# A change to a kernel

A Trainium2 kernel in Tile for eight cores. Each change is traced through the code before it is run; then its result is given, and at the end why.

## The inputs

From the reference program:

~~~python
kernel_name = 'mk_recurrent_d1_jaxref_r8_e7a584'
_drawn_inputs = setup_float32
def setup_float32(seed: int=0):
    np.random.seed(seed)
    _w = jnp.asarray
    def _L0_attn_setup():
        import jax, jax.numpy as jnp
        import numpy as np
        DIM = 512
        N_HEADS = 32
        HEAD_DIM = DIM // N_HEADS
        key = jax.random.key(0)
        k0, k1, k2, k3, k4 = jax.random.split(key, 5)
        B, T = (2, 256)
        x = jax.random.normal(k0, (B, T, DIM), dtype=jnp.float32)
        s = 1.0 / np.sqrt(DIM)
        wq = jax.random.normal(k1, (DIM, DIM), dtype=jnp.float32) * s
        wk = jax.random.normal(k2, (DIM, HEAD_DIM), dtype=jnp.float32) * s
        wv = jax.random.normal(k3, (DIM, HEAD_DIM), dtype=jnp.float32) * s
        wo = jax.random.normal(k4, (DIM, DIM), dtype=jnp.float32) * s
        return {'x': x, 'wq': wq, 'wk': wk, 'wv': wv, 'wo': wo}
    _L0_attn_in = _L0_attn_setup()
    def _L0_ffn_setup():
        import jax, jax.numpy as jnp
        import numpy as np
        THRESHOLD = 3.0
        def _ste_quant_rows(a):
            scale = jnp.max(jnp.abs(a), axis=-1, keepdims=True) / 127.0
            scale = jnp.maximum(scale, 1e-08)
            q = jnp.clip(jnp.round(a / scale), -127.0, 127.0) * scale
            return a + jax.lax.stop_gradient(q - a)
        def _linear8bit(x, W, b):
            col_max = jnp.max(jnp.abs(x), axis=tuple(range(x.ndim - 1)))
            outlier = col_max > THRESHOLD
            x_in = jnp.where(outlier, 0.0, x)
            x_out = jnp.where(outlier, x, 0.0)
            y = _ste_quant_rows(x_in) @ _ste_quant_rows(W).T
            y = y + x_out @ W.T + b
            return y
        key = jax.random.key(0)
        k1, k2, k3, k4, k5 = jax.random.split(key, 5)
        dim1, dim2 = (512, 2048)
        x = jax.random.normal(k1, (4, 256, dim1), dtype=jnp.float32)
        W1 = jax.random.normal(k2, (dim2, dim1), dtype=jnp.float32) * 0.02
        b1 = jax.random.normal(k3, (dim2,), dtype=jnp.float32) * 0.01
        W2 = jax.random.normal(k4, (dim1, dim2), dtype=jnp.float32) * 0.02
        b2 = jax.random.normal(k5, (dim1,), dtype=jnp.float32) * 0.01
        return {'x': x, 'W1': W1, 'b1': b1, 'W2': W2, 'b2': b2}
    _L0_ffn_in = _L0_ffn_setup()
    _d = {'L0_attn_x': _L0_attn_in['x'], 'L0_attn_wq': _L0_attn_in['wq'], 'L0_attn_wk': _L0_attn_in['wk'], 'L0_attn_wv': _L0_attn_in['wv'], 'L0_attn_wo': _L0_attn_in['wo'], 'L0_ffn_W1': _L0_ffn_in['W1'], 'L0_ffn_b1': _L0_ffn_in['b1'], 'L0_ffn_W2': _L0_ffn_in['W2'], 'L0_ffn_b2': _L0_ffn_in['b2']}
    _x0 = _d['L0_attn_x']
    _d['L0_attn_x'] = jax.random.normal(jax.random.fold_in(jax.random.key(0), 1), (4, 512, 512), dtype=_x0.dtype)
    del _x0
    return _d
def setup_float32(seed=0):
    import zlib
    import numpy as np
    out = dict(_drawn_inputs(seed))
    spreads = {}
    factors = {'L0_ffn_b1': 64.0, 'L0_ffn_b2': 62.185}
    for name, (base, spread) in spreads.items():
        noise = np.random.default_rng([zlib.crc32(name.encode()), seed]).standard_normal(out[name].shape)
        drawn = base * np.exp(spread * noise) if base else spread * noise
        out[name] = jnp.asarray(drawn.astype(out[name].dtype))
    for name, factor in factors.items():
        out[name] = (out[name] * factor).astype(out[name].dtype)
    return out
def setup_inputs():
    return {k: jnp.asarray(v).astype(jnp.bfloat16) for k, v in setup_float32(0).items()}
~~~

## The kernel

This version passes the check below. Parts that the changes do not touch are left out, as marked.

~~~python
from concourse import mybir
import concourse.bass as bass
from concourse.libnrt import ArmIdentity
from concourse.replica_groups import get_cc_xor_peer_info
ACT = mybir.ActivationFunctionType
OP = mybir.AluOpType
AX = mybir.AxisListType
BF = mybir.dt.bfloat16
F32 = mybir.dt.float32
I16 = mybir.dt.int16
MAGIC = 12582912.0
G8 = [list(range(8))]
def input_shard_spec():
    return {
        "L0_attn_x": (("core_a", "core_b"), None, None),
        "L0_ffn_W1": (("core_a", "core_b", "hbm"), None),
        "L0_ffn_W2": (("core_a", "core_b", "hbm"), None),
    }
def arrivals(arm):
    return sum(get_cc_xor_peer_info(arm.logical + r, r, node_id_4=arm.node_id_4).peer_dma_mask.bit_count()
               for r in range(1, 8))
def kernel(tc, ins, outs):
# ... lines 23 to 33 left out
    pid = nc.partition_id()
    par = pid % 2
    E = mybir.EngineType
# ... lines 37 to 44 left out
    ):
        xsrc = x_d.rearrange("o (h j s) c -> (o j) h s c", h=2, s=2)
        xt = wp.tile([128, 2, 2, 512], BF, name="xt")
        for h in range(2):
            nc.sync.dma_start(out=xt[:, h], in_=xsrc[:, h])
        w1 = wp.tile([128, 2, 512], BF, name="w1")
        nc.sync.dma_start(out=w1[:], in_=w1_d.rearrange("(t p) c -> p t c", p=128))
        wq = wp.tile([128, 4, 512], BF, name="wq")
        nc.sync.dma_start(out=wq[:], in_=wq_d.rearrange("(t p) d -> p t d", p=128))
        wkv = wp.tile([128, 4, 2, 16], BF, name="wkv")
        nc.sync.dma_start(out=wkv[:, :, 0], in_=wk_d.rearrange("(t p) d -> p t d", p=128))
        nc.sync.dma_start(out=wkv[:, :, 1], in_=wv_d.rearrange("(t p) d -> p t d", p=128))
        w2 = wp.tile([128, 1024], BF, name="w2")
        nc.sync.dma_start(out=w2[:], in_=w2_d.rearrange("o (h i) -> (o h) i", h=2))
        b1row = cp.tile([128, 2048], BF, name="b1row")
        wo = wp.tile([128, 4, 512], BF, name="wo")
        b2bc = cp.tile([128, 512], BF, name="b2bc")
        cm1 = wp.tile([128, 4], F32, name="cm1")
        cm1a = wp.tile([128, 8, 4], F32, name="cm1a")
        cm2 = wp.tile([128, 16], F32, name="cm2")
        cm2a = wp.tile([128, 8, 16], F32, name="cm2a")
        w1s = [wp.tile([128, 4, 128], BF, name=f"w1s{i}") for i in range(2)]
        w1a = [wp.tile([128, 8, 4, 128], BF, name=f"w1a{i}") for i in range(2)]
        w2s = wp.tile([128, 64, 16], BF, name="w2s")
        w2a = wp.tile([128, 8, 64, 16], BF, name="w2a")
        oa = [wp.tile([128, 8, 512], BF, name=f"oa{i}") for i in range(2)]
        shared = [cm1a[:], cm2a[:], w1a[0][:], w1a[1][:], w2a[:], oa[0][:], oa[1][:]]
        with (
            tc.collective(replica_groups=G8, shared_outs=shared, sems=7) as cc,
            tc.manual_schedule(engines={E.PE, E.DVE, E.Activation, E.Pool}),
        ):
            def gather(i, dst, src, pat):
                inc = cc.remote_dma_broadcast_einops(dst, src, remote_sem=cc.sems[i], repeat=pat)
                cc.wait_inc(cc.sems[i], inc, acquire=[dst])
            eps = cp.tile([128, 1], F32, name="eps")
            nc.vector.memset(eps[:], 1e-5)
            one1 = cp.tile([1, 1], F32, name="one1")
            nc.vector.memset(one1[:], 1.0)
            mhalf = cp.tile([128, 2], F32, name="mhalf")
            nc.vector.memset(mhalf[:], -0.5)
            magic = cp.tile([128, 1], F32, name="magic")
            nc.vector.memset(magic[:], MAGIC)
            nc.vector.memset(b1row[:].bitcast(F32), 0.0)
            zz = cp.tile([128, 512], BF, name="zz")
            nc.gpsimd.memset(zz[:].bitcast(F32), 0.0)
            pwarm = psS.tile([128, 512], F32, name="pwarm", tag="s")
            def keep_warm(n):
                for _ in range(n):
                    nc.tensor.matmul(pwarm[:], lhsT=zz[:, 0:128], rhs=zz[:], start=True, stop=True)
            nc.sync.dma_start(out=b1row[0:1, :], in_=b1_d[None, :])
            nc.sync.dma_start(out=wo[:], in_=wo_d.rearrange("(t p) d -> p t d", p=128))
            nc.sync.dma_start(out=b2bc[:], in_=b2_d[None, :].to_broadcast([128, 512]))
            warm = cp.tile([128, 1], F32, name="warm")
            nc.scalar.activation(warm[:], eps[:], ACT.Sqrt)
            idf = cp.tile([128, 128], F32, name="idf")
# ... lines 100 to 102 left out
            wkp = wp.tile([128, 4, 4, 32], BF, name="wkp")
            nc.vector.memset(wkp[:], 0.0)
            vz = wp.tile([128, 4, 48], BF, name="vz")
            nc.vector.memset(vz[:], 0.0)
            idb = cp.tile([128, 128], BF, name="idb")
            nidb = cp.tile([128, 128], BF, name="nidb")
            nc.vector.tensor_copy(idb[:], idf[:])
            nc.vector.tensor_scalar(out=nidb[:], in0=idf[:], scalar1=-1.0, scalar2=None, op0=OP.mult)
            mk2 = cp.tile([128, 2, 64], BF, name="mk2")
# ... lines 112 to 117 left out
            mk = cp.tile([128, 64], BF, name="mk")
            onesb = cp.tile([128, 256], BF, name="onesb")
            nc.gpsimd.memset(onesb[:], 1.0)
            oz = cp.tile([128, 64], BF, name="oz")
            nc.gpsimd.memset(oz[:], 0.0)
            nc.gpsimd.memset(oz[:, 31:32], 1.0)
            oz0 = cp.tile([128, 32], BF, name="oz0")
            nc.gpsimd.memset(oz0[:], 1.0)
            nc.gpsimd.memset(oz0[:, 1:8], 0.0)
            wqp = wp.tile([128, 4, 8, 4, 32], BF, name="wqp")
            nc.gpsimd.memset(wqp[:].bitcast(F32), 0.0)
            sel = cp.tile([128, 4, 4, 2, 16], BF, name="sel")
            r16 = cp.tile([128, 1], F32, name="r16")
# ... lines 131 to 134 left out
            xn = wp.tile([128, 2, 2, 512], BF, name="xn")
            xT = wp.tile([128, 4, 4, 2, 64], BF, name="xT")
            def own(ct):
                return xT[:, ct, :, 0, :]
            tps = {}
            def tokens(s, h):
                return xt[:, h, bass.ds(par if s == 0 else 1 - par, 1), :].rearrange("p s c -> p (s c)")
            def stats(s, h, mv):
                st = wp.tile([128, 6], F32, name=f"st{s}{h}")
                nc.vector.bn_stats(out=st[:], in_=tokens(s, h))
                nc.vector.bn_aggr(out=mv, in_=st[:])
            def transposes(s, h):
                tp = psM.tile([128, 4, 128], BF, name="tp", tag="m")
                tps[s, h] = tp
                for ct in range(4):
                    nc.tensor.transpose(tp[:, ct], xn[:, s, h, ct * 128:(ct + 1) * 128], idb[:])
            def untranspose(s, h):
                nc.scalar.copy(xT[:, :, 2 * h:2 * h + 2, s, :], tps[s, h][:].rearrange("p c (b j) -> p c b j", b=2))
            def row_scale(mx, n, tag):
                sc = wp.tile([n, mx.shape[1]], F32, name=f"sc{tag}")
                iv = wp.tile([n, mx.shape[1]], F32, name=f"iv{tag}")
                nc.vector.tensor_scalar(out=sc[:], in0=mx, scalar1=1.0 / 127.0, scalar2=1e-8, op0=OP.mult, op1=OP.max)
                nc.vector.reciprocal(iv[:], sc[:])
                return sc, iv
            def quant(eng, dst, src, sc, iv, tag, width):
                y = wp.tile([128, width], F32, name=f"y{tag}", tag=f"y{width}")
                eng.tensor_scalar(out=y[:], in0=src, scalar1=iv, scalar2=MAGIC, op0=OP.mult, op1=OP.add)
                eng.tensor_scalar(out=dst, in0=y[:], scalar1=-MAGIC, scalar2=sc, op0=OP.add, op1=OP.mult)
            w1T = wp.tile([128, 2, 4, 128], BF, name="w1T")
            mxw1 = [wp.tile([128, 1], F32, name=f"mxw1{t}") for t in range(2)]
            mv0 = [wp.tile([128, 2], F32, name=f"mv0{h}") for h in range(2)]
            rs0 = [wp.tile([128, 1], F32, name=f"rs0{h}") for h in range(2)]
            q1 = wp.tile([128, 2, 512], BF, name="q1")
            yw1 = wp.tile([128, 2, 512], F32, name="yw1", tag="y4")
            kT = wp.tile([128, 4, 128], BF, name="kT")
            qT = wp.tile([128, 8, 256], BF, name="qT")
            def w1_max(t):
                nc.vector.tensor_reduce(out=mxw1[t][:], in_=w1[:, t], op=OP.max, axis=AX.X, apply_absolute_value=True)
            def normalise(h):
                nc.vector.reciprocal(rs0[h][:], rs0[h][:])
                nc.vector.tensor_scalar(out=xn[:, 0, h], in0=tokens(0, h), scalar1=mv0[h][:, 0:1], scalar2=rs0[h][:],
                                        op0=OP.subtract, op1=OP.mult)
            def w1_transposes(t):
                tp = psO.tile([128, 4, 128], BF, name="tpw", tag="od"[t])
                for ct in range(4):
                    nc.tensor.transpose(tp[:, ct], w1[:, t, ct * 128:(ct + 1) * 128], idb[:])
                return tp
            def w1_delta(t):
                pd = [psO.tile([128, 2, 128], F32, name="pd", tag=tag) for tag in "od"]
                for ct in range(4):
                    c = slice(ct * 128, (ct + 1) * 128)
                    o = pd[ct // 2][:, ct % 2]
                    nc.tensor.matmul(o, lhsT=q1[:, t, c], rhs=idb[:], start=True, stop=False)
                    nc.tensor.matmul(o, lhsT=w1[:, t, c], rhs=nidb[:], start=False, stop=True)
                return pd
            def w1_mix(t, pd):
                dw = wp.tile([128, 2, 128], BF, name=f"dw{t}")
                for ct in range(2):
                    nc.scalar.mul(dw[:, ct], pd[1][:, ct], non1[:, 2 + ct:3 + ct])
                    nc.vector.scalar_tensor_tensor(out=w1s[t][:, ct], in0=pd[0][:, ct], scalar=non1[:, ct:ct + 1],
                                                   in1=w1T[:, t, ct], op0=OP.mult, op1=OP.add)
                return dw
            def round1(eng, dst, src, iv):
                eng.tensor_scalar(out=dst, in0=src, scalar1=iv, scalar2=MAGIC, op0=OP.mult, op1=OP.add)
            def round2(eng, dst, src, sc):
                eng.tensor_scalar(out=dst, in0=src, scalar1=-MAGIC, scalar2=sc, op0=OP.add, op1=OP.mult)
            def q_weights(ct, e):
                src = wq[:, ct].rearrange("p (n e d) -> p n e d", e=2, d=16)[:, :, e]
                (nc.scalar.copy if e else nc.gpsimd.tensor_copy)(
                    wqp[:, ct, 4 * e:4 * e + 4, :, 0:16].rearrange("p g i d -> p (g i) d"), src)
            pqs = {}
            def q_group(g2):
                if g2 % 2 == 0:
                    pqs[g2 // 2] = psS.tile([128, 2, 2, 256], F32, name="pq", tag="s")
                for k in range(2):
                    for ct in range(4):
                        nc.tensor.matmul(pqs[g2 // 2][:, k, g2 % 2], lhsT=wqp[:, ct, 4 * k + g2].rearrange("p i d -> p (i d)"),
                                         rhs=own(ct), start=ct == 0, stop=ct == 3)
            def q_copy(n):
                nc.scalar.copy(qT[:].rearrange("p (k g) t -> p k g t", k=2)[:, :, 2 * n:2 * n + 2], pqs[n][:])
# ... lines 215 to 225 left out
            cmh = wp.tile([128, 2, 4], F32, name="cmh")
# ... lines 227 to 236 left out
            mv1 = wp.tile([128, 2, 2], F32, name="mv1")
            rs1 = wp.tile([128, 2], F32, name="rs1")
            nm1 = wp.tile([128, 2], F32, name="nm1")
# ... lines 240 to 248 left out
            pqn = psS.tile([128, 2, 512], F32, name="pqn", tag="s")
            for t in range(2):
                for ct in range(4):
                    for b in range(2):
                        nc.tensor.matmul(pqn[64 * b:64 * b + 64, t], lhsT=own(ct)[:, 2 * t + b], rhs=wq[:, ct],
                                         start=ct == 0, stop=ct == 3, tile_position=(0, 64 * b))
            n2 = wp.tile([128, 2, 4], F32, name="n2")
            for t in range(2):
                qs = ap.tile([128, 512], F32, name="qs", tag="y")
                nc.scalar.activation(qs[:], pqn[:, t], ACT.Square, accum_out=n2[:, 0, t:t + 1])
            nc.scalar.copy(w1T[:, 1], tpw[1][:])
            q_group(0)
            pd1 = [w1_delta(0)]
            def masks(cma, n, tag):
                cg = wp.tile([128, n], F32, name=f"cg{tag}")
                non = wp.tile([128, n], F32, name=f"non{tag}")
                keep = wp.tile([128, n], I16, name=f"keep{tag}")
                nc.vector.tensor_reduce(out=cg[:], in_=cma[:].rearrange("p r f -> p f r"), op=OP.max, axis=AX.X)
                nc.vector.tensor_scalar(out=non[:], in0=cg[:], scalar1=3.0, scalar2=None, op0=OP.is_le)
                nc.vector.tensor_scalar(out=keep[:], in0=cg[:], scalar1=3.0, scalar2=32767.0, op0=OP.is_le, op1=OP.mult)
                return cg, non, keep
            def tokens_max(m, tag):
                tp = psM.tile([128, 2, 128], BF, name="tp", tag="m")
                mx = wp.tile([128, 2], F32, name=f"mx{tag}")
                for t in range(2):
                    nc.tensor.transpose(tp[:, t], m[:, t * 128:(t + 1) * 128], idb[:])
                return tp, mx
# ... lines 276 to 286 left out
            m1 = wp.tile([128, 4, 256], BF, name="m1")
# ... lines 288 to 299 left out
            qx = wp.tile([128, 2, 512], BF, name="qx")
            yx = [wp.tile([128, 512], F32, name=f"yx{h}") for h in range(2)]
            xq = wp.tile([128, 4, 256], BF, name="xq")
# ... lines 303 to 306 left out
            pk = psM.tile([128, 512], F32, name="pk", tag="m")
            for ct in range(4):
                nc.tensor.matmul(pk[:], lhsT=wkp[:, ct].rearrange("p i d -> p (i d)"),
                                 rhs=xT[:, ct].rearrange("p b s j -> p (b s j)"), start=ct == 0, stop=ct == 3)
            nc.scalar.activation(kT[:].rearrange("p b k -> p (b k)"), pk[:], ACT.Identity, bias=r16[:])
            pv = psM.tile([128, 4, 2, 16], F32, name="pv", tag="m")
            for kb in range(4):
                for ct in range(4):
                    nc.tensor.matmul(pv[:, kb].rearrange("p a d -> p (a d)"), lhsT=xT[:, ct, kb].rearrange("p s j -> p (s j)"),
                                     rhs=wkv[:, ct].rearrange("p a d -> p (a d)"), start=ct == 0, stop=ct == 3)
            nc.scalar.copy(vz[:, :, 16:32], pv[:, :, 1])
            ks = wp.tile([128, 4, 16], F32, name="ks")
            nc.scalar.activation(ks[:], pv[:, :, 0], ACT.Square)
            q_group(1)
            q_copy(0)
            nc.vector.tensor_copy(n2[:, 0, 2:4], n2[:, 0, 0:2])
            nc.vector.tensor_reduce(out=n2[:, 1], in_=ks[:], op=OP.add, axis=AX.X)
            nm = wp.tile([128, 2], F32, name="nm")
            nc.vector.tensor_reduce(out=nm[:], in_=n2[:], op=OP.max, axis=AX.X)
            pn = psS.tile([1, 2, 128], F32, name="pn", tag="s")
            for k in range(2):
                nc.tensor.transpose(pn[:, k], nm[:, k:k + 1], idf[:])
            w1_max(1)
            scw11, ivw11 = row_scale(mxw1[1][:], 128, "w11")
            round1(nc.gpsimd, yw1[:, 1], w1[:, 1], ivw11[:])
            round2(nc.gpsimd, q1[:, 1], yw1[:, 1], scw11[:])
            big = wp.tile([1, 2], F32, name="big")
            nc.vector.tensor_reduce(out=big[:], in_=pn[:], op=OP.max, axis=AX.X)
            nc.vector.tensor_tensor(big[:, 0:1], big[:, 0:1], big[:, 1:2], op=OP.mult)
            safe = wp.tile([1, 1], mybir.dt.int32, name="safe")
            nc.vector.tensor_scalar(out=safe[:], in0=big[:, 0:1], scalar1=16.0 * 60.0 ** 2, scalar2=None, op0=OP.is_le)
            pdx = [psS.tile([128, 2, 256], F32, name="pdx0", tag="s"), psO.tile([128, 2, 256], F32, name="pdx1", tag="o")]
            for h in range(2):
                for ct in range(4):
                    c = slice(ct * 128, (ct + 1) * 128)
                    o = pdx[ct // 2][:, ct % 2, h * 128:(h + 1) * 128]
                    nc.tensor.matmul(o, lhsT=qx[:, h, c], rhs=idb[:], start=True, stop=False)
                    nc.tensor.matmul(o, lhsT=xn[:, 0, h, c], rhs=nidb[:], start=False, stop=True)
            q_group(2)
            dx = wp.tile([128, 2, 256], BF, name="dx")
            for ct in range(2):
                nc.scalar.mul(dx[:, ct], pdx[1][:, ct], non1[:, 2 + ct:3 + ct])
                nc.vector.scalar_tensor_tensor(out=xq[:, ct].rearrange("p (a b) -> p a b", a=4),
                                               in0=pdx[0][:, ct].rearrange("p (a b) -> p a b", a=4),
                                               scalar=non1[:, ct:ct + 1], in1=own(ct), op0=OP.mult, op1=OP.add)
            nc.vector.tensor_tensor(xq[:, 2:4].rearrange("p c (a b) -> p c a b", a=4),
                                    dx[:].rearrange("p c (a b) -> p c a b", a=4), xT[:, 2:4, :, 0, :], op=OP.add)
            pd1.append(w1_delta(1))
            dw = w1_mix(1, pd1[1])
            nc.vector.tensor_tensor(w1s[1][:, 2:4], dw[:], w1T[:, 1, 2:4], op=OP.add)
            nc.vector.tensor_copy(mk[:], mk2[:, bass.ds(par, 1), :].rearrange("p s q -> p (s q)"))
            def shift():
                am = wp.tile([128, 2, 4, 2, 64], F32, name="am", tag="m2")
                am1 = wp.tile([128, 2, 2, 4, 64], BF, name="am1", tag="y4")
                nc.gpsimd.memset(am[:], 0.0)
                nc.gpsimd.memset(am1[:], 0.0)
                for t in range(2):
                    nc.gpsimd.affine_select(out=am[:, t, :, 0], in_=am[:, t, :, 0], compare_op=OP.is_ge, fill=-1e38,
                                            base=128 * t, pattern=[[-64, 4], [-1, 64]], channel_multiplier=1)
                    for v in range(2):
                        nc.gpsimd.affine_select(out=am1[:, v, t], in_=am1[:, v, t], compare_op=OP.is_ge, fill=-1e38,
                                                base=128 * t + v - 1, pattern=[[-64, 4], [-1, 64]], channel_multiplier=1)
                    nc.vector.tensor_copy(am[:, t, :, 1], am1[:, bass.ds(par, 1), t].rearrange("p v b j -> p (v b) j"))
                sh = wp.tile([128, 2, 4, 32], BF, name="sh")
                nc.vector.memset(sh[:], 0.0)
                mr = wp.tile([128, 2, 4], F32, name="mr")
                for g in range(8):
                    for t in range(2):
                        for i in range(4):
                            r0 = 32 * i
                            sr = psS.tile([128, 512], F32, name="sr", tag="s")
                            nc.tensor.matmul(sr[:], lhsT=qT[r0:r0 + 17, g, 128 * t:128 * t + 128],
                                             rhs=kT[r0:r0 + 17].rearrange("p b k -> p (b k)"),
                                             start=True, stop=True, tile_position=(r0, 0))
                            sm = ap.tile([128, 512], F32, name="sm", tag="y")
                            nc.vector.tensor_tensor(sm[:], sr[:], am[:, t].rearrange("p b s j -> p (b s j)"), op=OP.add)
                            nc.vector.tensor_reduce(out=mr[:, t, i:i + 1], in_=sm[:], op=OP.max, axis=AX.X)
                    nc.vector.tensor_scalar(out=sh[:, :, :, 16], in0=mr[:], scalar1=-1.0, scalar2=None, op0=OP.mult)
                    st_ = psS.tile([128, 2, 128], BF, name="st_", tag="s")
                    for t in range(2):
                        nc.tensor.transpose(st_[:, t], sh[:, t].rearrange("p i d -> p (i d)"), idb[:])
                    nc.vector.tensor_tensor(qT[:, g], qT[:, g], st_[:].rearrange("p t q -> p (t q)"), op=OP.add)
            hT = wp.tile([128, 16, 256], BF, name="hT")
            phs = {}
            def ffn1_bias(t, rp):
                n = t * 4 + rp
                pool, tag = {2: (psO, "o"), 3: (psO, "d")}.get(n % 4, (psM, "m"))
                ph = phs[t, rp] = pool.tile([128, 2, 256], F32, name="ph", tag=tag)
                for k in range(2):
                    f0 = (rp * 2 + k) * 256 + t * 128
                    nc.tensor.matmul(ph[:, k], lhsT=b1row[:, f0:f0 + 128], rhs=onesb[:], start=k == 0, stop=False,
                                     skip_group_check=True)
            def ffn1(t, rp):
                ffn1_mm(t, rp)
                ffn1_out(t, rp)
            def ffn1_mm(t, rp):
                ph = phs[t, rp]
                for k in range(2):
                    for ct in range(4):
                        nc.tensor.matmul(ph[:, k], lhsT=w1a[t][:, rp * 2 + k, ct], rhs=xq[:, ct], start=False,
                                         stop=k == 1 and ct == 3, skip_group_check=True)
            def ffn1_out(t, rp):
                ph = phs[t, rp]
                i0 = rp * 4 + t
                (nc.vector.tensor_copy if rp % 2 else nc.scalar.copy)(hT[:, i0:i0 + 3:2], ph[:])
                nc.vector.tensor_reduce(out=cm2[:, i0:i0 + 3:2], in_=ph[:], op=OP.max, axis=AX.X,
                                        apply_absolute_value=True)
# ... lines 414 to 417 left out
            aT = wp.tile([128, 4, 256], BF, name="aT")
# ... lines 419 to 421 left out
            def score(half, G, e, u, kT, qT):
                es = (0, 1) if half == 0 else (e,)
                w = 192 if half == 0 else 448
                s_ = psS.tile([128, 2, 512], F32, name="s", tag="s")
                p = probs[half, G, e, u] = pp.tile([128, 2, len(es), w], BF, name="p", tag=f"p{half}")
# ... lines 427 to 443 left out
            def values(half, G, es):
                if G == 0 and 0 in es:
                    nums[half] = psO.tile([128, 4, 128], F32, name="num", tag="o")
                    dens[half] = psO.tile([128, 128], F32, name="den", tag="d")
                num, den, nkb = nums[half], dens[half], len(first[half])
                for nd in range(2):
                    for e in es:
                        g = e * 4 + G
                        for kb in range(nkb):
                            f, c = first[half][kb], start[half][kb]
                            for i in range(4):
                                u, v = divmod(i, 2)
                                if half == 0:
                                    rhs = probs[0, G, 0, u][:, v, e, c:c + 128 - f]
                                else:
                                    rhs = probs[1, G, e, u][:, v, 0, c:c + 128 - f]
                                beg, end = G == 0 and e == 0 and kb == 0, G == 3 and e == 1 and kb == nkb - 1
                                if nd == 0:
                                    o, lhs = num[32 * i:32 * i + 32, G, f:128], vz[:, kb, 16 - 16 * e:48 - 16 * e]
                                else:
                                    o, lhs = den[32 * i:32 * i + 32, f:128], oz[:, 31 - g:63 - g] if g else oz0[:]
                                nc.tensor.matmul(o, lhsT=lhs, rhs=rhs, start=beg, stop=end, skip_group_check=True,
                                                 tile_position=(0, 32 * i))
            def heads(half):
                rd = ap.tile([128, 128], BF, name="rd", tag="rd")
                ns = ap.tile([128, 4, 128], F32, name="ns", tag="ns")
                nc.scalar.copy(ns[:], nums[half][:])
                with nc.allow_low_precision("softmax weights are bf16"):
                    nc.vector.reciprocal(rd[:], dens[half][:])
                pb = psS.tile([128, 4, 128], F32, name="pb", tag="s")
                for G in range(4):
                    nc.tensor.matmul(pb[:, G], lhsT=sel[:, G].rearrange("p i e d -> p (i e d)"), rhs=rd[:],
                                     start=True, stop=True)
                nc.vector.tensor_tensor(aT[:, :, 128 * half:128 * half + 128], ns[:], pb[:], op=OP.mult)
            def sc0(G):
                for u in range(2):
                    score(0, G, 0, u, kT, qT)
            def sc1(G, e):
                for u in range(2):
                    score(1, G, e, u, kT, qT)
            def val(half, G):
                values(half, G, (0, 1))
            mxw2 = wp.tile([128, 1], F32, name="mxw2")
            q2 = wp.tile([128, 1024], BF, name="q2")
            w2T = wp.tile([128, 64, 16], BF, name="w2T")
            q2T = wp.tile([128, 64, 16], BF, name="q2T")
            mrow = wp.tile([1, 64], F32, name="mrow")
            mrow2 = wp.tile([1, 64, 2], F32, name="mrow2")
            w2x = {}
            def w2_max():
                nc.vector.tensor_reduce(out=mxw2[:], in_=w2[:], op=OP.max, axis=AX.X, apply_absolute_value=True)
            def w2_row():
                w2x["p"] = psS.tile([128, 2, 512], F32, name="prc", tag="s")
                pr = w2x["p"][0:1, 0, 0:128]
                nc.tensor.transpose(pr, mxw2[:], idf[:])
                nc.vector.tensor_reduce(out=mrow[:], in_=pr.rearrange("p (o h) -> p o h", h=2), op=OP.max, axis=AX.X)
                nc.vector.tensor_copy(mrow2[:], mrow[:].unsqueeze(2).to_broadcast([1, 64, 2]))
            def w2_quant():
                pc = w2x["p"][:, 1, 0:1]
                nc.tensor.matmul(pc, lhsT=mrow2[:].rearrange("p o h -> p (o h)"), rhs=one1[:], start=True, stop=True)
                sc, iv = row_scale(pc, 128, "w2")
                yw2 = wp.tile([128, 1024], F32, name="yw2", tag="y4")
                round1(nc.gpsimd, yw2[:], w2[:], iv[:])
                round2(nc.gpsimd, q2[:], yw2[:], sc[:])
            def w2_transposes(src, dst, f):
                tp = psS.tile([128, 8, 128], BF, name="tp", tag="s")
                for i in range(8):
                    nc.tensor.transpose(tp[:, i], src[:, i * 128:(i + 1) * 128], idb[:])
                nc.scalar.mul(dst[:].rearrange("p o (h i) -> p h i o", h=2), tp[:].rearrange("p i (o h) -> p h i o", h=2), f)
            for rp in range(4):
                ffn1_bias(0, rp)
            safe_v = nc.values_load(safe[0:1, 0:1], engines=(E.PE, E.DVE, E.Pool), min_val=0, max_val=1)
            ffn1_mm(0, 0)
            q_group(3)
            q_copy(1)
            ffn1_mm(0, 1)
            with tc.If(safe_v == 0):
                shift()
            gather(2, w1a[1][:], w1s[1][:], "R p a b -> S p R a b")
            w2_max()
            ffn1_out(0, 0)
            ffn1_out(0, 1)
            sc0(0)
            w2_row()
            ffn1(0, 2)
            ffn1_bias(1, 0)
            ffn1(0, 3)
            w2_quant()
            ffn1_bias(1, 1)
            ffn1(1, 0)
            sc0(1)
            ffn1_bias(1, 2)
            ffn1(1, 1)
            ffn1_bias(1, 3)
            w2_transposes(w2, w2T, 2.0 ** -24)
            ffn1(1, 2)
            sc0(2)
            ffn1(1, 3)
            gather(3, cm2a[:], cm2[:], "R p f -> S p R f")
            w2_transposes(q2, q2T, 1.0)
            sc0(3)
            val(0, 0)
            val(0, 1)
            val(0, 2)
            val(0, 3)
            heads(0)
            sc1(0, 0)
            cg2, non2, keep2 = masks(cm2a, 16, "2")
            non2b = wp.tile([128, 16], BF, name="non2b")
            nc.vector.tensor_copy(non2b[:], non2[:])
            nc.vector.tensor_tensor(w2s[:], q2T[:], non2b[:].unsqueeze(1).to_broadcast([128, 64, 16]), op=OP.mult)
            nc.vector.tensor_tensor(w2s[:], w2s[:], w2T[:], op=OP.add)
            gather(4, w2a[:], w2s[:], "R p a b -> S p R a b")
            up2 = wp.tile([128, 16], F32, name="up2")
            nc.vector.tensor_scalar(out=up2[:], in0=non2[:], scalar1=1.0 - 2.0 ** 24, scalar2=2.0 ** 24, op0=OP.mult, op1=OP.add)
            hS = wp.tile([128, 16, 256], BF, name="hS")
            m2 = wp.tile([128, 16, 256], BF, name="m2", tag="m2")
            def h_masked(i):
                if i % 2:
                    nc.scalar.mul(hS[:, i], hT[:, i], up2[:, i:i + 1])
                else:
                    nc.gpsimd.tensor_scalar(out=hS[:, i], in0=hT[:, i], scalar1=up2[:, i:i + 1], scalar2=0.0,
                                            op0=OP.mult, op1=OP.add)
                nc.vector.tensor_scalar(out=m2[:, i].bitcast(I16), in0=hT[:, i].bitcast(I16), scalar1=keep2[:, i:i + 1],
                                        scalar2=None, op0=OP.bitwise_and)
            for n, (G, e) in enumerate(((0, 1), (1, 0), (1, 1))):
                sc1(G, e)
                for i in range((0, 6, 12)[n], (6, 12, 16)[n]):
                    h_masked(i)
                if n == 2:
                    val(1, 0)
            for k in (8, 4, 2, 1):
                nc.vector.tensor_tensor(m2[:, 0:k], m2[:, 0:k], m2[:, k:2 * k], op=OP.max)
            tph, mxh = tokens_max(m2[:, 0], "h")
            nc.vector.tensor_reduce(out=mxh[:], in_=tph[:], op=OP.max, axis=AX.X)
            sc2, iv2 = row_scale(mxh[:], 128, "h")
            bc = psM.tile([128, 256], F32, name="bc", tag="m")
            for t in range(2):
                nc.tensor.matmul(bc[:, t * 128:(t + 1) * 128], lhsT=iv2[:, t:t + 1].to_broadcast([128, 128]),
                                 rhs=idf[:], start=True, stop=True)
            hq = wp.tile([128, 2, 16, 128], BF, name="hq", tag="m2")
            py = []
            zh = {}
            def h_scale(n):
                t, i = zs[n]
                zh[n] = ap.tile([128, 4, 128], F32, name="zh", tag=f"zh{n % 2}")
                c = slice(t * 128, (t + 1) * 128)
                nc.vector.tensor_tensor(zh[n][:], hS[:, i:i + 4, c], bc[:, c].unsqueeze(1).to_broadcast([128, 4, 128]), op=OP.mult)
            def h_round(n):
                t, i = zs[n]
                y, o = zh[n][:].rearrange("p i j -> p (i j)"), hq[:, t, i:i + 4].rearrange("p i j -> p (i j)")
                if n in (1, 3, 5):
                    nc.scalar.activation(y, y, ACT.Identity, bias=magic[:])
                    nc.gpsimd.tensor_scalar(out=o, in0=y, scalar1=-MAGIC, scalar2=1.0, op0=OP.add, op1=OP.mult)
                else:
                    nc.vector.tensor_scalar(out=o, in0=y, scalar1=MAGIC, scalar2=MAGIC, op0=OP.add, op1=OP.subtract)
            def ffn2(t, i):
                if i == 0:
                    py.append(psM.tile([128, 512], F32, name=f"py{t}", tag="m"))
                for k in range(i, i + 4):
                    nc.tensor.matmul(py[t][:], lhsT=hq[:, t, k], rhs=w2a[:, :, :, k], start=k == 0, stop=k == 15)
            zs = [(t, i) for t in range(2) for i in range(0, 16, 4)]
            od = out_d.rearrange("b (h j s) c -> j h b s c", h=2, s=2)
            rank = nc.sync.partition_id()
            us = {}
            def gate(t):
                y = ap.tile([128, 512], F32, name="y", tag="y")
                th = ap.tile([128, 512], F32, name="th", tag="th")
                us[t] = ap.tile([128, 512], BF, name="u", tag="u")
                nc.vector.scalar_tensor_tensor(out=y[:], in0=py[t][:], scalar=sc2[:, t:t + 1], in1=b2bc[:], op0=OP.mult, op1=OP.add)
                nc.scalar.activation(th[:], y[:], ACT.Tanh, scale=0.5)
                nc.vector.scalar_tensor_tensor(out=us[t][:], in0=th[:], scalar=1.0, in1=y[:], op0=OP.add, op1=OP.mult)
            pws = {}
            def project(t):
                pws[t] = psS.tile([128, 512], F32, name="pw", tag="s")
                for G in range(4):
                    nc.tensor.matmul(pws[t][:], lhsT=aT[:, G, t * 128:(t + 1) * 128], rhs=wo[:, G], start=G == 0, stop=G == 3)
            def output(t):
                nc.vector.scalar_tensor_tensor(out=us[t][:], in0=pws[t][:], scalar=0.5, in1=us[t][:], op0=OP.mult, op1=OP.mult)
                nc.vector.tensor_tensor(oa[t][:, 0], us[t][:], xt[:, t, bass.ds(par, 1), :].rearrange("p s c -> p (s c)"), op=OP.add)
                for arm in tc.SwitchCoreId([E.Pool], n=128):
                    r = arm.logical % 8
                    if r:
                        to = get_cc_xor_peer_info(arm.logical, r, node_id_4=arm.node_id_4)
                        cc.remote_dma(oa[t][:, r], oa[t][:, 0], remote_sem=cc.sems[5 + t], pid=to.peer_pid,
                                      routing_id=to.peer_routing_id, dma_engine_mask=to.peer_dma_mask)
                    else:
                        cc.wait_inc(cc.sems[5 + t], arrivals(arm), acquire=[oa[t][:]])
                with tc.If(rank == 0):
                    nc.sync.dma_start(out=od[:, t].rearrange("j b s c -> j b (s c)"),
                                      in_=oa[t][:].rearrange("j (b s) c -> j b (s c)", s=2))
            def z(n):
                if n < 7:
                    h_scale(n + 1)
                h_round(n)
            h_scale(0)
            z(0)
            sc1(2, 0)
            z(1)
            ffn2(*zs[0])
            z(2)
            sc1(2, 1)
            ffn2(*zs[1])
            z(3)
            val(1, 1)
            ffn2(*zs[2])
            z(4)
            sc1(3, 0)
            ffn2(*zs[3])
            z(5)
            gate(0)
            val(1, 2)
            sc1(3, 1)
            ffn2(*zs[4])
            z(6)
            ffn2(*zs[5])
            project(0)
            output(0)
            z(7)
            val(1, 3)
            heads(1)
            ffn2(*zs[6])
            project(1)
            ffn2(*zs[7])
            gate(1)
            output(1)
~~~

## The check

Each version is built for the chip and then run in the instruction-level simulator with its race detector on. The run must end, and the outputs must be finite and agree with the reference within bounds. A version can fail by a data race, a semaphore race, a deadlock, NaN or inf, wrong values, a read of memory that it has not written, or a refusal by the build. The simulator fills memory that was never written with NaN and refuses most reads of bytes that still belong to an earlier tile. Tile gives a tile its slot at its first write; tiles of one tag take their slots in the order in which the code first writes them, while other ready work may be reordered; a deadlock over slots is found when the kernel is built. The race detector takes semaphore waits and drains, with what follows from them, as order. Queue order serves between TensorE's matmuls and transposes, except in the row-tile case below; on another engine it does not order a compute instruction's write after an earlier compute instruction's read, whatever the distance. It also counts as data races, when nothing orders them, two engines on one PSUM bank and 32-partition quadrant, reads included; two matmuls from different row tiles of one tiling mode into one bank and quadrant; and two Pool instructions in which different Q7 cores both read or both write the same 16 partitions, the cores being counted from each operand's start partition. A wait on an engine's compute instruction covers its earlier compute instructions. Most reads of SBUF or PSUM bytes last written under another tensor's name are refused, padding included.

## Change 1, to the kernel above

~~~diff
--- before.py
+++ after.py
@@ -70,7 +70,7 @@
         oa = [wp.tile([128, 8, 512], BF, name=f"oa{i}") for i in range(2)]
         shared = [cm1a[:], cm2a[:], w1a[0][:], w1a[1][:], w2a[:], oa[0][:], oa[1][:]]
         with (
-            tc.collective(replica_groups=G8, shared_outs=shared, sems=7) as cc,
+            tc.collective(replica_groups=G8, shared_outs=shared, sems=8) as cc,
             tc.manual_schedule(engines={E.PE, E.DVE, E.Activation, E.Pool}),
         ):
             def gather(i, dst, src, pat):
@@ -82,8 +82,6 @@
             nc.vector.memset(one1[:], 1.0)
             mhalf = cp.tile([128, 2], F32, name="mhalf")
             nc.vector.memset(mhalf[:], -0.5)
-            magic = cp.tile([128, 1], F32, name="magic")
-            nc.vector.memset(magic[:], MAGIC)
             nc.vector.memset(b1row[:].bitcast(F32), 0.0)
             zz = cp.tile([128, 512], BF, name="zz")
             nc.gpsimd.memset(zz[:].bitcast(F32), 0.0)
@@ -259,6 +257,7 @@
             nc.scalar.copy(w1T[:, 1], tpw[1][:])
             q_group(0)
             pd1 = [w1_delta(0)]
+            q_group(1)
             def masks(cma, n, tag):
                 cg = wp.tile([128, n], F32, name=f"cg{tag}")
                 non = wp.tile([128, n], F32, name=f"non{tag}")
@@ -317,25 +316,16 @@
             nc.scalar.copy(vz[:, :, 16:32], pv[:, :, 1])
             ks = wp.tile([128, 4, 16], F32, name="ks")
             nc.scalar.activation(ks[:], pv[:, :, 0], ACT.Square)
-            q_group(1)
             q_copy(0)
             nc.vector.tensor_copy(n2[:, 0, 2:4], n2[:, 0, 0:2])
             nc.vector.tensor_reduce(out=n2[:, 1], in_=ks[:], op=OP.add, axis=AX.X)
             nm = wp.tile([128, 2], F32, name="nm")
             nc.vector.tensor_reduce(out=nm[:], in_=n2[:], op=OP.max, axis=AX.X)
-            pn = psS.tile([1, 2, 128], F32, name="pn", tag="s")
-            for k in range(2):
-                nc.tensor.transpose(pn[:, k], nm[:, k:k + 1], idf[:])
             w1_max(1)
             scw11, ivw11 = row_scale(mxw1[1][:], 128, "w11")
             round1(nc.gpsimd, yw1[:, 1], w1[:, 1], ivw11[:])
             round2(nc.gpsimd, q1[:, 1], yw1[:, 1], scw11[:])
-            big = wp.tile([1, 2], F32, name="big")
-            nc.vector.tensor_reduce(out=big[:], in_=pn[:], op=OP.max, axis=AX.X)
-            nc.vector.tensor_tensor(big[:, 0:1], big[:, 0:1], big[:, 1:2], op=OP.mult)
-            safe = wp.tile([1, 1], mybir.dt.int32, name="safe")
-            nc.vector.tensor_scalar(out=safe[:], in0=big[:, 0:1], scalar1=16.0 * 60.0 ** 2, scalar2=None, op0=OP.is_le)
-            pdx = [psS.tile([128, 2, 256], F32, name="pdx0", tag="s"), psO.tile([128, 2, 256], F32, name="pdx1", tag="o")]
+            pdx = [psM.tile([128, 2, 256], F32, name="pdx0", tag="m"), psO.tile([128, 2, 256], F32, name="pdx1", tag="o")]
             for h in range(2):
                 for ct in range(4):
                     c = slice(ct * 128, (ct + 1) * 128)
@@ -343,6 +333,9 @@
                     nc.tensor.matmul(o, lhsT=qx[:, h, c], rhs=idb[:], start=True, stop=False)
                     nc.tensor.matmul(o, lhsT=xn[:, 0, h, c], rhs=nidb[:], start=False, stop=True)
             q_group(2)
+            pn = psS.tile([1, 2, 128], F32, name="pn", tag="s")
+            for k in range(2):
+                nc.tensor.transpose(pn[:, k], nm[:, k:k + 1], idf[:])
             dx = wp.tile([128, 2, 256], BF, name="dx")
             for ct in range(2):
                 nc.scalar.mul(dx[:, ct], pdx[1][:, ct], non1[:, 2 + ct:3 + ct])
@@ -351,6 +344,11 @@
                                                scalar=non1[:, ct:ct + 1], in1=own(ct), op0=OP.mult, op1=OP.add)
             nc.vector.tensor_tensor(xq[:, 2:4].rearrange("p c (a b) -> p c a b", a=4),
                                     dx[:].rearrange("p c (a b) -> p c a b", a=4), xT[:, 2:4, :, 0, :], op=OP.add)
+            big = wp.tile([1, 2], F32, name="big")
+            nc.vector.tensor_reduce(out=big[:], in_=pn[:], op=OP.max, axis=AX.X)
+            nc.vector.tensor_tensor(big[:, 0:1], big[:, 0:1], big[:, 1:2], op=OP.mult)
+            safe = wp.tile([1, 1], mybir.dt.int32, name="safe")
+            nc.vector.tensor_scalar(out=safe[:], in0=big[:, 0:1], scalar1=16.0 * 60.0 ** 2, scalar2=None, op0=OP.is_le)
             pd1.append(w1_delta(1))
             dw = w1_mix(1, pd1[1])
             nc.vector.tensor_tensor(w1s[1][:, 2:4], dw[:], w1T[:, 1, 2:4], op=OP.add)
@@ -464,12 +462,18 @@
                                     o, lhs = den[32 * i:32 * i + 32, f:128], oz[:, 31 - g:63 - g] if g else oz0[:]
                                 nc.tensor.matmul(o, lhsT=lhs, rhs=rhs, start=beg, stop=end, skip_group_check=True,
                                                  tile_position=(0, 32 * i))
-            def heads(half):
+            hd = {}
+            def heads_copy(half):
                 rd = ap.tile([128, 128], BF, name="rd", tag="rd")
                 ns = ap.tile([128, 4, 128], F32, name="ns", tag="ns")
                 nc.scalar.copy(ns[:], nums[half][:])
+                ds = ap.tile([128, 128], F32, name="ds", tag="ds")
+                nc.scalar.copy(ds[:], dens[half][:])
+                hd[half] = ns, rd, ds
+            def heads(half):
+                ns, rd, ds = hd[half]
                 with nc.allow_low_precision("softmax weights are bf16"):
-                    nc.vector.reciprocal(rd[:], dens[half][:])
+                    nc.vector.reciprocal(rd[:], ds[:])
                 pb = psS.tile([128, 4, 128], F32, name="pb", tag="s")
                 for G in range(4):
                     nc.tensor.matmul(pb[:, G], lhsT=sel[:, G].rearrange("p i e d -> p (i e d)"), rhs=rd[:],
@@ -510,44 +514,48 @@
                 for i in range(8):
                     nc.tensor.transpose(tp[:, i], src[:, i * 128:(i + 1) * 128], idb[:])
                 nc.scalar.mul(dst[:].rearrange("p o (h i) -> p h i o", h=2), tp[:].rearrange("p i (o h) -> p h i o", h=2), f)
-            for rp in range(4):
-                ffn1_bias(0, rp)
+            w2_max()
+            ffn1_bias(0, 0)
+            ffn1_bias(0, 1)
+            ffn1_mm(0, 0)
             safe_v = nc.values_load(safe[0:1, 0:1], engines=(E.PE, E.DVE, E.Pool), min_val=0, max_val=1)
-            ffn1_mm(0, 0)
+            ffn1_out(0, 0)
             q_group(3)
             q_copy(1)
+            ffn1_bias(0, 2)
+            ffn1_bias(0, 3)
             ffn1_mm(0, 1)
             with tc.If(safe_v == 0):
                 shift()
             gather(2, w1a[1][:], w1s[1][:], "R p a b -> S p R a b")
-            w2_max()
-            ffn1_out(0, 0)
             ffn1_out(0, 1)
             sc0(0)
+            ffn1(0, 2)
             w2_row()
-            ffn1(0, 2)
             ffn1_bias(1, 0)
             ffn1(0, 3)
             w2_quant()
             ffn1_bias(1, 1)
-            ffn1(1, 0)
+            ffn1_mm(1, 0)
             sc0(1)
+            ffn1_out(1, 0)
             ffn1_bias(1, 2)
             ffn1(1, 1)
             ffn1_bias(1, 3)
+            sc0(2)
+            ffn1(1, 2)
             w2_transposes(w2, w2T, 2.0 ** -24)
-            ffn1(1, 2)
-            sc0(2)
             ffn1(1, 3)
             gather(3, cm2a[:], cm2[:], "R p f -> S p R f")
+            sc0(3)
             w2_transposes(q2, q2T, 1.0)
-            sc0(3)
             val(0, 0)
             val(0, 1)
+            sc1(0, 0)
             val(0, 2)
             val(0, 3)
-            heads(0)
-            sc1(0, 0)
+            heads_copy(0)
+            sc1(0, 1)
             cg2, non2, keep2 = masks(cm2a, 16, "2")
             non2b = wp.tile([128, 16], BF, name="non2b")
             nc.vector.tensor_copy(non2b[:], non2[:])
@@ -566,12 +574,18 @@
                                             op0=OP.mult, op1=OP.add)
                 nc.vector.tensor_scalar(out=m2[:, i].bitcast(I16), in0=hT[:, i].bitcast(I16), scalar1=keep2[:, i:i + 1],
                                         scalar2=None, op0=OP.bitwise_and)
-            for n, (G, e) in enumerate(((0, 1), (1, 0), (1, 1))):
-                sc1(G, e)
-                for i in range((0, 6, 12)[n], (6, 12, 16)[n]):
-                    h_masked(i)
-                if n == 2:
-                    val(1, 0)
+            for i in range(4):
+                h_masked(i)
+            sc1(1, 0)
+            for i in range(4, 8):
+                h_masked(i)
+            sc1(1, 1)
+            for i in range(8, 12):
+                h_masked(i)
+            val(1, 0)
+            sc1(2, 0)
+            for i in range(12, 16):
+                h_masked(i)
             for k in (8, 4, 2, 1):
                 nc.vector.tensor_tensor(m2[:, 0:k], m2[:, 0:k], m2[:, k:2 * k], op=OP.max)
             tph, mxh = tokens_max(m2[:, 0], "h")
@@ -593,77 +607,90 @@
                 t, i = zs[n]
                 y, o = zh[n][:].rearrange("p i j -> p (i j)"), hq[:, t, i:i + 4].rearrange("p i j -> p (i j)")
                 if n in (1, 3, 5):
-                    nc.scalar.activation(y, y, ACT.Identity, bias=magic[:])
+                    nc.gpsimd.tensor_scalar(out=y, in0=y, scalar1=1.0, scalar2=MAGIC, op0=OP.mult, op1=OP.add)
                     nc.gpsimd.tensor_scalar(out=o, in0=y, scalar1=-MAGIC, scalar2=1.0, op0=OP.add, op1=OP.mult)
                 else:
                     nc.vector.tensor_scalar(out=o, in0=y, scalar1=MAGIC, scalar2=MAGIC, op0=OP.add, op1=OP.subtract)
-            def ffn2(t, i):
-                if i == 0:
+            def ffn2(t, i, c=slice(0, 512)):
+                if i == 0 and len(py) == t:
                     py.append(psM.tile([128, 512], F32, name=f"py{t}", tag="m"))
                 for k in range(i, i + 4):
-                    nc.tensor.matmul(py[t][:], lhsT=hq[:, t, k], rhs=w2a[:, :, :, k], start=k == 0, stop=k == 15)
+                    nc.tensor.matmul(py[t][:, c], lhsT=hq[:, t, k], rhs=w2a[:, c.start // 64:c.stop // 64, :, k],
+                                     start=k == 0, stop=k == 15)
             zs = [(t, i) for t in range(2) for i in range(0, 16, 4)]
             od = out_d.rearrange("b (h j s) c -> j h b s c", h=2, s=2)
             rank = nc.sync.partition_id()
             us = {}
-            def gate(t):
-                y = ap.tile([128, 512], F32, name="y", tag="y")
-                th = ap.tile([128, 512], F32, name="th", tag="th")
-                us[t] = ap.tile([128, 512], BF, name="u", tag="u")
-                nc.vector.scalar_tensor_tensor(out=y[:], in0=py[t][:], scalar=sc2[:, t:t + 1], in1=b2bc[:], op0=OP.mult, op1=OP.add)
+            pws = {}
+            def gate(t, c):
+                w = c.stop - c.start
+                y = ap.tile([128, w], F32, name="y", tag="y")
+                th = ap.tile([128, w], F32, name="th", tag="th")
+                u = us[t, c.start] = ap.tile([128, w], BF, name="u", tag="u")
+                nc.vector.scalar_tensor_tensor(out=y[:], in0=py[t][:, c], scalar=sc2[:, t:t + 1], in1=b2bc[:, c], op0=OP.mult, op1=OP.add)
                 nc.scalar.activation(th[:], y[:], ACT.Tanh, scale=0.5)
-                nc.vector.scalar_tensor_tensor(out=us[t][:], in0=th[:], scalar=1.0, in1=y[:], op0=OP.add, op1=OP.mult)
-            pws = {}
+                nc.vector.scalar_tensor_tensor(out=u[:], in0=th[:], scalar=1.0, in1=y[:], op0=OP.add, op1=OP.mult)
             def project(t):
                 pws[t] = psS.tile([128, 512], F32, name="pw", tag="s")
                 for G in range(4):
                     nc.tensor.matmul(pws[t][:], lhsT=aT[:, G, t * 128:(t + 1) * 128], rhs=wo[:, G], start=G == 0, stop=G == 3)
-            def output(t):
-                nc.vector.scalar_tensor_tensor(out=us[t][:], in0=pws[t][:], scalar=0.5, in1=us[t][:], op0=OP.mult, op1=OP.mult)
-                nc.vector.tensor_tensor(oa[t][:, 0], us[t][:], xt[:, t, bass.ds(par, 1), :].rearrange("p s c -> p (s c)"), op=OP.add)
+            def output(t, c, sem):
+                u = us[t, c.start]
+                nc.vector.scalar_tensor_tensor(out=u[:], in0=pws[t][:, c], scalar=0.5, in1=u[:], op0=OP.mult, op1=OP.mult)
+                nc.vector.tensor_tensor(oa[t][:, 0, c], u[:], xt[:, t, bass.ds(par, 1), c].rearrange("p s c -> p (s c)"), op=OP.add)
                 for arm in tc.SwitchCoreId([E.Pool], n=128):
                     r = arm.logical % 8
                     if r:
                         to = get_cc_xor_peer_info(arm.logical, r, node_id_4=arm.node_id_4)
-                        cc.remote_dma(oa[t][:, r], oa[t][:, 0], remote_sem=cc.sems[5 + t], pid=to.peer_pid,
+                        cc.remote_dma(oa[t][:, r, c], oa[t][:, 0, c], remote_sem=cc.sems[sem], pid=to.peer_pid,
                                       routing_id=to.peer_routing_id, dma_engine_mask=to.peer_dma_mask)
                     else:
-                        cc.wait_inc(cc.sems[5 + t], arrivals(arm), acquire=[oa[t][:]])
+                        cc.wait_inc(cc.sems[sem], arrivals(arm), acquire=[oa[t][:, :, c]])
                 with tc.If(rank == 0):
-                    nc.sync.dma_start(out=od[:, t].rearrange("j b s c -> j b (s c)"),
-                                      in_=oa[t][:].rearrange("j (b s) c -> j b (s c)", s=2))
+                    for b in (range(1) if c.stop - c.start == 512 else range(4)):
+                        if c.stop - c.start == 512:
+                            nc.sync.dma_start(out=od[:, t].rearrange("j b s c -> j b (s c)"),
+                                              in_=oa[t][:].rearrange("j (b s) c -> j b (s c)", s=2))
+                        else:
+                            nc.sync.dma_start(out=od[:, t, b, :, c], in_=oa[t][:, 2 * b:2 * b + 2, c])
             def z(n):
                 if n < 7:
                     h_scale(n + 1)
                 h_round(n)
+            full, left, right = slice(0, 512), slice(0, 256), slice(256, 512)
             h_scale(0)
+            sc1(2, 1)
             z(0)
-            sc1(2, 0)
             z(1)
             ffn2(*zs[0])
+            val(1, 1)
             z(2)
-            sc1(2, 1)
+            sc1(3, 0)
             ffn2(*zs[1])
             z(3)
-            val(1, 1)
             ffn2(*zs[2])
+            heads(0)
             z(4)
-            sc1(3, 0)
+            sc1(3, 1)
             ffn2(*zs[3])
             z(5)
-            gate(0)
             val(1, 2)
-            sc1(3, 1)
-            ffn2(*zs[4])
+            gate(0, full)
+            ffn2(*zs[4], left)
+            project(0)
             z(6)
-            ffn2(*zs[5])
-            project(0)
-            output(0)
+            ffn2(*zs[5], left)
+            output(0, full, 5)
             z(7)
+            ffn2(*zs[6], left)
             val(1, 3)
+            heads_copy(1)
+            ffn2(*zs[7], left)
+            gate(1, left)
             heads(1)
-            ffn2(*zs[6])
+            for n in range(4, 8):
+                ffn2(*zs[n], right)
             project(1)
-            ffn2(*zs[7])
-            gate(1)
-            output(1)
+            gate(1, right)
+            output(1, left, 6)
+            output(1, right, 7)
~~~

### Trace

1. The hunks in order.
- `sems=8`: one more collective semaphore.
- `magic` tile and its memset removed.
- `q_group(1)` moves up, next to `w1_delta(0)`; it writes `pqs[0]`, tag "s".
- `pn` (tag "s") moves behind `q_group(2)`; `pdx[0]` moves from psS "s" to psM "m".
- `big` and `safe` move behind the `xq` sums.
- `heads` splits: `heads_copy` evacuates num and den on ScalarE, with a new `ds` tile in `ap`.
- FFN1, score and W2 calls are reordered; `w2_max` moves up.
- `h_masked` is spread over sc1(1,0), sc1(1,1) and sc1(2,0).
- `h_round` odd cases go wholly to Pool; `ffn2`, `gate` and `output` take a column slice `c`.
- The tail is reordered; the second output goes in halves on semaphores 6 and 7.

2. Does `magic` keep a reader? The printed reader, `bias=magic[:]`, is replaced by `scalar1=1.0, scalar2=MAGIC`. Lines 240-248 and 288-306 are left out, so another reader cannot be excluded; the verdict does not lean on one. The new Pool operation has SBUF fp32 in and out, the form `round1` already gives gpsimd. It multiplies by 1 and adds MAGIC, storing fp32, so rounding happens there; the next Pool instruction subtracts MAGIC. Both start at partition 0, so each Q7 core rereads its own 16 partitions.

3. `q_group(1)` writes `pqs[0][:, k, 1]`. Tile `pq` is [2,2,256] fp32, 4 KiB, so k selects a bank. Its start clears the bank's bits while half 0 is already stopped, and the Trainium skill's PSUM page says bits, not data, are cleared. `q_copy(0)` follows both groups. This holds.

4. Tag "s" now runs pqn, pq0, pq1, pn, then shift or sc0. Pool depth is left out; two slots are assumed as the tight case. pq1 follows the Squares on pqn. pn needs pq0 released by `q_copy(0)`, issued before. sc0(0) needs pq1 (released by `q_copy(1)`) and pn (released by the `big` reduction). `safe` is written before `values_load`; the PE work that its chain needs stands earlier on PE. No cycle appears.

5. Tag "m" with two slots: pk, pv, pdx0, ph(0,0), ph(0,1). pdx0 follows the kT activation; ph(0,0) follows the pv readers; ph(0,1) follows the `xq` operation that reads `pdx[0]`. `pdx0` is 2×256×4 = 2 KiB, one bank. All those readers are issued earlier.

6. FFN1 slots. n=0,1 use "m", n=2 "o", n=3 "d". Bias(1,0) reuses ph(0,0), whose `ffn1_out(0, 0)` now stands earlier still; bias(1,1) follows out(0,1); bias(1,2) and (1,3) follow ffn1(0,2) and (0,3). `ffn1_out(1,0)` sits after sc0(1), but the next "m" user, tph, is far below. cm2 entries are all written before `gather(3, ...)`. `w2_max` still precedes `w2_row`, and `w2_quant` precedes the q2 transposes.

7. `heads_copy(0)` reads num and den before val(1,0) first writes the next ones. `rd` gets its slot only at the reciprocal. `ds` is written by ScalarE before DVE reads it. heads(0) reads ns, and heads_copy(1) comes later in every queue, so even one slot suffices for ns and ds. aT columns 0:128 are written by heads(0) before project(0); 128:256 by heads(1) before project(1).

8. Probability tiles, tag "p1": two per sc1. Old peak: sc1(0,0)…(1,1) gives 8 before val(1,0). New: 8, val(1,0) → 4, sc1(2,0) 6, sc1(2,1) 8, val(1,1) → 4, sc1(3,0) 6, sc1(3,1) 8, val(1,2) → 4. The peak is equal. With only six slots, could an exp waiting for val(1,1) stop PE? Between stand ffn2(zs[0]) and earlier matmuls, whose inputs come from DVE and from hS written earlier on ScalarE and Pool; PE reaches val(1,1). The same goes for sc1(3,1) and val(1,2): ffn2(zs[3]) depends on Pool rounding, no longer on ScalarE.

9. py1 takes py0's "m" slot, since h_scale(7), in z(6), still reads bc; ffn2(zs[4], left) stands before z(6). PE waits there for DVE. DVE before h_scale(7) has gate(0), needing py0 complete (ffn2(zs[3]), earlier) and Tanh, whose predecessors need PE only up to val(1,2), also earlier. project(0) is read only by output(0), after z(6). The wait ends.

10. Halves of py1. Left runs k=0..15 with n=4..7, start and stop at its ends; right then starts in the same bank and clears bits only. `rhs=w2a[:, 0:4, :, k]` is 4×64 = 256 columns, right is 4:8. `len(py) == t` is 2 ≠ 1 on the second pass, so no new tile. gate(1,left) reads on DVE before the right matmuls in code; Tile orders same-bank pairs of two engines within a tensor. That closes the bank collision.

11. `u` in `ap`: gate(1,left) writes u(1,0); gate(1,right) writes u(1,256); only then does output(1,left) read u(1,0). Does that need two slots? Yes. With one slot the right gate waits for a DVE reader queued behind it, a cycle. The old order, gate-output-gate-output, needed one. The depth of `ap` is left out. `zh{n%2}` also works with one slot per tag, so the old code proves nothing; yet a pool kept apart from `wp` and `cp` suggests rotation. A depth of one would deadlock; nothing printed sets it. `y` and `th` are consumed inside each gate.

12. Output half indices. `od[:, t, b, :, c]` is [128,2,256], matched by `oa[t][:, 2 * b:2 * b + 2, c]`; order (b s) agrees, b=0..3 covering ranks 0..7. The full case runs b once. `xt[:, t, ds, c]` merges a size-1 s with 256 columns; the am1 copy already merges a size-1 v whose step does not match.

13. Semaphores: 5, 6 and 7 each count one transfer per peer; `arrivals` sums mask bits, independent of width. Separate semaphores keep early right-half completions from filling the left wait, the danger the Trainium skill's DMA page describes. Peers only send, so core 0's Pool waits cannot block them. The right half's DVE write is byte-disjoint from the left transfer.

14. Weighing: the printed lines give no certain failure. The riskiest new access is the right-half matmul into the bank gate(1,left) reads, closed by Tile's same-bank ordering and the left group's stop at k=15. The residual risk is a deadlock over `u` if `ap` has one slot, and after it a hidden reader of `magic`. The forecast is a pass.

Verdict before the run: it passes the check (chance of passing: 73 in 100).

### Result

The version passed the check.

## Why change 1 passed

A near version deadlocked:

~~~text
concourse.bass_interp.DeadlockException: Deadlock detected!
Tile den_1445 (needed by I-1478, InstMatmult from kernel.py::463) is waiting for a slot of tag 'd' of pool 'psO' (bufs=1); all of that tag's slots are held by den_1176.
If the tiles on a line above must be live at the same time, raise bufs= for their tag or give some of them another tag.
Core 0, ins I-1479, InstMatmult from kernel.py::463 deadlocked waiting for instruction I-1478, InstMatmult from kernel.py::463 to start in instruction I-1479
Core 0, ins I-1480, InstMatmult from kernel.py::463 deadlocked waiting for instruction I-1478, InstMatmult from kernel.py::463 to start in instruction I-1480
[cut]
~~~

From that version to this one:

~~~diff
--- before.py
+++ after.py
@@ -468,9 +468,11 @@
                 ns = ap.tile([128, 4, 128], F32, name="ns", tag="ns")
                 nc.scalar.copy(ns[:], nums[half][:])
-                hd[half] = ns, rd
+                ds = ap.tile([128, 128], F32, name="ds", tag="ds")
+                nc.scalar.copy(ds[:], dens[half][:])
+                hd[half] = ns, rd, ds
             def heads(half):
-                ns, rd = hd[half]
+                ns, rd, ds = hd[half]
                 with nc.allow_low_precision("softmax weights are bf16"):
-                    nc.vector.reciprocal(rd[:], dens[half][:])
+                    nc.vector.reciprocal(rd[:], ds[:])
                 pb = psS.tile([128, 4, 128], F32, name="pb", tag="s")
                 for G in range(4):
~~~

The easiest place to break is the single den slot. `heads(0)` now stands after `ffn2(*zs[2])`, while `val(1, 0)` writes the second half's `den` before `tokens_max`. The message gives tag 'd' of 'psO' as `bufs=1`, and Tile gives a slot at the first write, so the first `den` must have had its last read by then.

The line that keeps this right is `nc.scalar.copy(ds[:], dens[half][:])` in `heads_copy(0)`, which precedes `val(1, 0)`. The reciprocal then reads `ds`, an SBUF tile.

The near version's `heads` read `dens[half][:]` itself. On the call order printed here, that DVE reciprocal stands behind `h_scale`, which reads `bc`; the PE matmuls into `bc` stand behind `val(1, 0)`; and `val(1, 0)` waits for the slot that the reciprocal would release. This is the likely cycle behind den_1445, needed by I-1478 while den_1176 holds the slot; the message itself names only the slot and the waiting matmuls. `num` was already safe through `nc.scalar.copy(ns[:], nums[half][:])`.

In the passing parent the whole `heads(0)`, reciprocal included, preceded `val(1, 0)`.

On a chip. No chip run of this version is shown, and a pass in the simulator leaves that open.

The trace in hindsight. The forecast was right. Step 7 decided it: both PSUM tiles are read out before `val(1,0)`, though it did not say that 'd' has one slot.

Step 2, "Lines 240-248 and 288-306 are left out": the definitions of `qx`, `yx` and `xq` in that span are printed, and further parts are left out too. Its "SBUF fp32 in and out, the form `round1` already gives gpsimd" is not exact: the printed `round1` calls on Pool read the bf16 tiles `w1` and `w2`, with a per-partition `scalar1`.

Step 13, "core 0's Pool waits": `cc.wait_inc` in its default form executes nothing and holds no engine; later accesses to the `acquire=` buffers wait.

Steps 4 and 5 assumed two slots; step 8 tried six; step 11 left the depth of `ap` open. The pass settles that no unseen reader of `magic` breaks the build and that `u` does not deadlock.

To carry over. When a late consumer of a PSUM tile moves past the first write of the next tile of its tag, count that tag's slots and, where no other slot is free, check that no read of the old tile, of the denominator as well as the numerator, depends on that write or on work behind it.
